# A change to a kernel

A Trainium2 kernel in raw Bass. Each change is traced through the code before it is run; then its result is given, and at the end why.

## The inputs

From the reference program:

~~~python
kernel_name = 'mk_flamingo_gated_d1_seqx_r4_1a95cb'
~~~

The reference program's inputs, by name, type and shape:

~~~text
x: float32 [8, 100, 512]
ctx_1024: float32 [8, 361, 256]
mask_BxS2_bf1: bool [8, 361]
g_xattn: float32 [1]
g_ffn: float32 [1]
L0_xattn_Wq: float32 [512, 2048]
L0_xattn_Wk: float32 [256, 1024]
L0_xattn_Wv: float32 [256, 1024]
L0_xattn_Wo: float32 [2048, 512]
L0_ffn_w_ln1: float32 [512]
L0_ffn_wq: float32 [512, 512]
L0_ffn_bq: float32 [512]
L0_ffn_wk: float32 [512, 512]
L0_ffn_bk: float32 [512]
L0_ffn_wv: float32 [512, 512]
L0_ffn_bv: float32 [512]
L0_ffn_wo: float32 [512, 512]
L0_ffn_w_ln2: float32 [512]
L0_ffn_w_router: float32 [512, 8]
L0_ffn_w_gate_e: float32 [8, 512, 352]
L0_ffn_w_up_e: float32 [8, 512, 352]
L0_ffn_w_down_e: float32 [8, 352, 512]
L0_ffn_w_sh_gate: float32 [512, 1408]
L0_ffn_w_sh_up: float32 [512, 1408]
L0_ffn_w_sh_down: float32 [1408, 512]
L0_ffn_w_sh_eg: float32 [512, 1]
~~~

## The kernel

This version passes the check below. Parts that the changes do not touch are left out, as marked.

~~~python
from contextlib import ExitStack
from itertools import chain
import numpy as np
import concourse.bass as bass
from concourse import mybir
F = mybir.dt.float32
R = mybir.dt.float32r
BF = mybir.dt.bfloat16
U8 = mybir.dt.uint8
U32 = mybir.dt.uint32
I32 = mybir.dt.int32
ALU = mybir.AluOpType
ACT = mybir.ActivationFunctionType
AX = mybir.AxisListType.X
B, T, D = 8, 100, 512
S, C = 361, 256
# ... lines 17 to 19 left out
NE, EI = 8, 352
HB = 4
HT = HB * T
TT = B * T
KD = D // 128
CH = [(0, 128), (128, 128), (256, S - 256)]
NJ = 11
NB = 20
# ... lines 28 to 30 left out
XW = D + NE + 1
TROWS = TT + 128
# ... lines 33 to 39 left out
ROUTE = {"order": 2, ("sg", 0): 5, "picks": 6, ("sg", 1): 8, "pad": 10, "eid": 11, "pos": 12, "idx": 13, "mine": 14}
# ... lines 41 to 58 left out
        self.eng, self.met = eng, {}
    def wait_ge(self, semaphore, value):
        if self.met.get(id(semaphore), 0) < value:
            self.met[id(semaphore)] = value
            self.eng.wait_ge(semaphore, value)
# ... lines 64 to 112 left out
def take(groups, n=None):
    part = groups[:n]
    del groups[:n]
    return [s for g in part for s in g]
# ... lines 117 to 155 left out
def steps_routed(s1, beside):
    part = ("fetch_e",)
    between = [[("scale", b)] for b in range(B)] + [[("srow", 0, i)] for i in range(HB)]
    for i in range(NB + 1):
        if i < NB:
# ... lines 161 to 163 left out
        if i < NB:
            yield from (part, part, ("eu", i))
        yield from take(s1, (i + 1) * beside // (NB + 1) - i * beside // (NB + 1))
        if i + 1 < NB:
            yield ("xt", i + 1)
        if i + 3 < NB:
# ... lines 170 to 175 left out
    yield ("give", NB - 1)
def steps_ffn():
# ... lines 178 to 235 left out
    yield from take(ep, 1)
    yield from take(po, 2)
    yield from take(ep, 1)
    yield from take(po)
    yield ("moe1",)
    s0 = [g for j in range(1, NJ) for g in up_groups(j, 0, j == 1)]
    ep = epilogue_groups(1)
    for _ in range(9):
        yield from take(ep, 1)
        yield from take(s0, 1)
    s0 += down_groups(0)
    for n in (2, 1, 1, 3):
        yield from take(ep, 1)
        yield from take(s0, n)
    yield ("rank",)
    for b in range(B):
        yield ("rows", b)
        yield from take(s0, 1)
        if b >= B - AHEAD["e"]:
            yield ("fetch_e",)
    s1 = s0 + [g for j in range(NJ) for g in up_groups(j, 1)] + down_groups(1)
    yield from take(s1, 4)
    yield ("xload", 0)
    yield ("xload", 1)
# ... lines 260 to 272 stand in the diff
    out = [("k", b0, g) for g in range(3)]
    for i, (b, g) in enumerate(steps):
        if i + 3 < NS:
            out.append(("k", *steps[i + 3]))
        if b == b0 and g < 3:
            out.append(("v", b, 0, g))
        if 3 <= g <= 5:
            out.append(("v", b, 1, g - 3))
        if g == 1 and b > b0:
            out.append(("v", b, 0, 2))
        if b < last and g >= 6:
            out.append(("v", b + 1, 0, g - 6))
        if g == 5 and b + 2 <= last:
            out += [("ct", b + 2, k) for k in range(2)]
    return out
class Plan:
    def __init__(self):
        self.jobs = [attention_jobs(h) for h in range(2)]
        self.job, self.job_bank = {}, {}
        self.job_end = []
        n = 0
        for jobs in self.jobs:
            for at, key in enumerate(jobs):
                self.job[key], self.job_bank[key] = n + 1, 2 + at % 3
# ... lines 297 to 364 left out
    def banks(self):
        empty = {6: ("dve_x1", 7), 7: ("dve_x1", 8)}
        self.bank, self.bank_free = {}, {}
# ... lines 368 to 371 left out
        def use(key, gone):
            nonlocal n
            bank = ring[n % len(ring)]
            self.bank[key], self.bank_free[key] = bank, empty[bank]
            empty[bank] = gone
            n += 1
        for s in self.ffn:
            if s[:2] == ("qk", 1):
                use(s, ("act_f", 8 + s[2] + 1))
            elif s[0] == "vbat":
                use(s, ("dve_v", HB + s[1] + 1))
            elif s[0] == "po":
                use(s, ("act_ytf", s[1] * KD + s[2] + 1))
            elif s[0] == "er":
                use(s, ("dve_x2", s[1] * HB + s[2] + 1))
            elif s[0] == "eh":
                use(s, ("dve_h2", s[1] * HB + s[2] + 1))
            elif s[0] == "elog":
                use(s, ("act_lt", s[1] + 1))
            elif s[0] == "esoft":
                use(s, ("dve_l", s[1] + 1))
            elif s[0] == "moe1":
                empty |= {0: ("act_fe", 32), 1: ("act_fe", 32), 2: ("act_fe", 32), 5: ("act_fe", 32), 3: ("act_ft", 16), 4: ("dve_cx", 8)}
                n, ring = 0, list(range(8))
            elif s[0] == "gate":
                gone = signal("act_th")
                use(s, gone if s[2] else signal("dve_silu"))
            elif s[0] == "up":
                use(s, signal("dve_gu"))
            elif s[0] == "down" and s[3] == 0:
                use(s[:3], ("act_y", s[1] * KD + s[2] + 1))
            elif s[0] == "rank":
                use(s, ("dve_route", ROUTE["pos"]))
            elif s[0] == "xt":
                use(s, ("dve_xe", s[1] + 1))
            elif s[0] == "eg":
                use(s, ("act_et", s[1] + 1))
            elif s[0] == "eu":
                use(s, ("dve_em", s[1] + 1))
            elif s[0] == "ea":
                use(s, ("dve_ea", s[1] + 1))
# ... lines 413 to 419 stand in the diff
            if s[0] == "gate":
                self.tile[s[1:]] = len(self.tile)
def flamingo_kernel(nc, x, ctx_in, mask, g_x, g_f, Wq, Wk, Wv, Wo, w_ln1, wq, b_q, wk, b_k, wv, b_v, wo,
                    w_ln2, w_router, w_gate, w_up, w_down, sh_gate, sh_up, sh_down, sh_eg,
                    c_id, c_causal, c_cos, c_sin, s_x1, s_comb, out):
    top = ExitStack()
    plan = Plan()
    handles = {}
    def sem(name):
        if name not in handles:
            handles[name] = top.enter_context(nc.semaphore(name))
        return handles[name]
    banks = [top.enter_context(nc.psum_tensor(f"bank{i}", [128, 512], F)) for i in range(8)]
    P_ = Region(nc, SB_START)
    ident = P_.place("ident", [128, 128])
    mask8 = P_.place("mask8", [T, B * S], U8)
    anyv = P_.place("anyv", [T, B])
    gx = P_.place("gx", [T, 1])
    gf = P_.place("gf", [T, 1])
    tgx = P_.place("tgx", [T, 1])
    tgf = P_.place("tgf", [T, 1])
    stat = P_.place("stat", [T, B, 6])
    mv = P_.place("mv", [T, B, 2])
    rs = P_.place("rs", [T, B])
# ... lines 444 to 456 left out
    Z = P_.place("Z", [T, B, D])
# ... lines 458 to 483 left out
    XR = C_.place("XR", [T, HB, D])
    X = C_.place("X", [T, HB, D])
    XTh = C_.place("XTh", [128, KD, HT], R)
    XTl = C_.place("XTl", [128, KD, HT], R)
    F_ = Region(nc, ffn0, work0)
# ... lines 489 to 493 left out
    for h in range(2):
        QT[h] = F_.place(f"QT{h}", [128, KD, HT])
        KT[h] = F_.place(f"KT{h}", [128, KD, HT])
        V[h] = F_.place(f"V{h}", [T, HB, D])
# ... lines 498 to 502 left out
    bvb = F_.place("bvb", [T, D])
    after1 = F_.at
    ln2b = F_.place("ln2b", [T, D])
# ... lines 506 to 519 left out
    sg = F_.place("sg", [T, B])
    picks = F_.place("picks", [T, B, NE], BF)
    before = F_.place("before", [T, T], BF)
# ... lines 523 to 532 left out
    weight = F_.place("weight", [128, NB])
    target = F_.place("target", [128, NB], U32)
    spot = F_.place("spot", [128, 1])
    io20 = F_.place("io20", [128, NB, NE])
    past = F_.place("past", [128, NB, NE])
    eidf = F_.place("eidf", [128, NB])
    eid = F_.place("eid", [128, NB], I32)
    E_ = Region(nc, work0 + 4 * (KD * HT + HB * D))
    ln1b = E_.place("ln1b", [T, D])
# ... lines 542 to 559 left out
    yo = D0.ring("yo", 2, [128, D])
    Y = Region(nc, work0 + 4 * KD * HT + 992).place("Y", [128, KD, HT])
# ... lines 562 to 564 left out
    begun = Q_.place("begun", [128, NB, NE])
    metas = Q_.place("metas", [128, NB, NE + 1])
# ... lines 567 to 570 left out
    XB = S1.ring("XB", 2, [128, D])
# ... lines 572 to 575 left out
    sums = Region(nc, half1, after1).place("sums", [T, B, D])
    s_rows = nc.dram_tensor("s_rows", (XROWS, XW), F, kind="Internal").ap()
    s_sum = nc.dram_tensor("s_sum", (TROWS, D), F, kind="Internal").ap()
# ... lines 579 to 612 left out
        elif s[0] in ("gate", "up"):
# ... lines 614 to 629 left out
    def part_shape(u):
        what, _, n = plan.parts[u]
        return (EC[n][1], D) if what == "ed" else (128, 2 * EI)
# ... lines 633 to 637 left out
    def batch_slice(b):
        return slice(b % HB * T, (b % HB + 1) * T)
    def step_index(b, g):
        return b * NKV + g
    def sync_program(eng):
        sp = Waiter(eng)
        fetched = {"x": 0, "f": 0, "e": 0}
        def load(key, pieces):
            r = plan.raw[key]
            if r >= 4:
                name, value = plan.raw_lo[r - 4]
                sp.wait_ge(sem(name), value)
# ... lines 650 to 656 left out
        def key_value_weights(c):
            cs = slice(c % 4 * 256, (c % 4 + 1) * 256)
            load(("kv", c), [(rows4, kpn(Wk if c < 4 else Wv)[:, :, cs])])
        expert = {}
        asked = {"f": 0, "e": 0}
        def load_part():
# ... lines 663 to 667 left out
            if i not in expert:
                sp.wait_ge(sem("dve_route"), ROUTE["eid"])
                expert[i] = eng.value_load(eid[0:1, i:i + 1], min_val=0, max_val=NE - 1)
            if u >= SLOTS["e"]:
                name, value = plan.part_lo[u - SLOTS["e"]]
                sp.wait_ge(sem(name), value)
            else:
                sp.wait_ge(sem("pe_po"), 2 * KD)
            e = bass.ds(expert[i], 1)
            if what == "ed":
                o, rows = EC[n]
                dst, src = eraw[u % 6][0:rows, 0:D], w_down[e, o:o + rows, :].rearrange("e p n -> (e p) n")
            else:
                dst = eraw[u % 6][:, :].rearrange("p (k n) -> p k n", k=2)
                src = expert_in[what][e, :, 2 * n:2 * n + 2, :].rearrange("e p k n -> (e p) k n")
            eng.dma_start(dst, src).then_inc(sem(f"dma_er{u % 6}"), 16)
        def x_load_block(i):
            if i >= 2:
                return
            for b in range(B - 3, B):
                sp.wait_ge(sem(f"dma_sc{row_slot[b]}"), rows_stored[b])
            sp.wait_ge(sem("pe_up"), NJ)
            eng.dma_start(XB[i % 2][:, :], s_rows[i * 128:(i + 1) * 128, 0:D]).then_inc(sem(f"dma_xb{i % 2}"), 16)
        def store(b):
# ... lines 692 to 699 stand in the diff
            n = XROWS // T * XW
            for o in range(0, n, HB * D):
                w = min(HB * D, n - o)
                eng.dma_start(v[:, o:o + w], z[:, 0:w]).then_inc(sem("dma_zero"), 16)
            eng.dma_start(s_sum[TT:TT + 64, :], Z[0:64, HB, :]).then_inc(sem("dma_zero"), 16)
            eng.dma_start(s_sum[TT + 64:TROWS, :], Z[0:64, HB, :]).then_inc(sem("dma_zero"), 16)
        def lay_out_units():
            sp.wait_ge(sem("pe_o"), 2)
            for n, (dst, src) in enumerate(unit_parts):
                if n >= 3:
                    sp.wait_ge(sem(f"dma_unit{n % 3}"), 16 * (n // 3))
                eng.dma_start(dst, src).then_inc(sem(f"dma_unit{n % 3}"), 16)
        for i in (1, 3):
            eng.dma_start(X[:, i, :], x[i]).then_inc(sem(f"dma_x{i}"), 16)
        for name, *a in steps_head():
            if name == "fetch_x":
                fetch("x")
            elif name == "kv":
                key_value_weights(*a)
        zero_rows()
        for _ in range(KD):
            fetch("x")
        lay_out_units()
        for name, *a in steps_mid():
            if name == "fetch_x":
                fetch("x")
        for _ in range(KD):
            fetch("x")
        for name, *a in plan.ffn:
            if name == "fetch_x":
                fetch("x")
            elif name == "fetch":
                for i in range(3):
                    sp.wait_ge(sem(f"dma_unit{i}"), 16 * len(range(i, len(unit_parts), 3)))
                ahead = 3 if fetched["x"] == n_units["x"] else 1
                while fetched["f"] < min(asked["f"] + ahead, n_units["f"]):
                    fetch("f")
                asked["f"] += 1
            elif name == "fetch_e":
                while fetched["e"] < asked["e"] + 5 and fetched["e"] < n_units["e"]:
                    load_part()
# ... lines 741 to 751 stand in the diff
        fetched = {"x": 0, "f": 0, "e": 0}
        own = [0]
        def inverse_root(o, var, eps):
            own[0] += 1
            eng.activation(o, var, ACT.Ln, bias=eps).then_inc(sem("act_own"), 1)
            act.wait_ge(sem("act_own"), own[0])
            return eng.activation(o, o, ACT.Exp, scale=-0.5)
        def fetch(stream):
            u = fetched[stream]
            if u == n_units[stream]:
                return
            fetched[stream] = u + 1
            key = (stream, u)
            r = plan.raw[key]
            act.wait_ge(sem(f"dma_raw{r % 4}"), raw_value[key])
            if u >= SLOTS[stream]:
                name, value = plan.unit_done[stream][u - SLOTS[stream]]
                act.wait_ge(sem(name), value)
            eng.activation(weights(stream, u)[:, 0, :, :], raw[r % 4][:, :, :], ACT.Copy).then_inc(sem("act_w"), 1)
        def fetch_part():
            u = fetched["e"]
            if u == n_units["e"]:
                return
# ... lines 775 to 783 left out
        def key_value_weights(c):
            wh = WKh if c < 4 else WVh
            cs = slice(c % 4 * 256, (c % 4 + 1) * 256)
            r = plan.raw["kv", c]
            act.wait_ge(sem(f"dma_raw{r % 4}"), raw_value["kv", c])
            eng.activation(wh[:, :, cs], rows4(raw[r % 4]), ACT.Copy).then_inc(sem("act_kv"), 1)
# ... lines 790 to 797 left out
        def x_turn(half, i):
            act.wait_ge(sem("pe_xt"), half * HB + i + 1)
            cs = slice(i * T, (i + 1) * T)
            src = turned_rows(half, i)[:, 0:KD * T].rearrange("p (k t) -> p k t", k=KD)
            eng.activation(XTh[:, :, cs], src, ACT.Copy).then_inc(sem("act_xt"), 1)
# ... lines 803 to 807 left out
        def constants():
# ... lines 809 to 811 left out
            eng.dma_start(Z[:, 0, 0:T], c_causal).then_inc(sem("dma_c"), 16)
# ... lines 813 to 836 left out
        def attention(half):
# ... lines 838 to 846 left out
            def v_tile(b, hv, c):
# ... lines 848 to 852 left out
                vs = slice(hv * 512, (hv + 1) * 512)
# ... lines 854 to 919 left out
        def norm1(b):
# ... lines 921 to 923 left out
            eng.dma_start(s_sum[b * T:(b + 1) * T, :], XR[:, b % HB, :]).then_inc(sem("dma_st1"), 16)
# ... lines 925 to 931 left out
        def ffn_constants():
            act.wait_ge(sem("pe_wo"), 32)
            eng.dma_start(bvb[:, :], bass.AP(b_v.tensor, 0, [[0, T], [1, D]])).then_inc(sem("dma_c2"), 16)
            eng.dma_start(ln2b[:, :], bass.AP(w_ln2.tensor, 0, [[0, T], [1, D]])).then_inc(sem("dma_c2"), 16)
# ... lines 936 to 1013 left out
        def down(h, f, c):
# ... lines 1015 to 1019 left out
            if h:
                act.wait_ge(sem("pe_sr"), HB)
            eng.activation(Y[:, f, :], banks[plan.bank["down", h, f]][:, 0:HT], ACT.Copy).then_inc(sem("act_y"), 1)
# ... lines 1023 to 1028 left out
        def x_load_block(i):
            if i == 0:
                for b in range(B - 3, B):
                    act.wait_ge(sem(f"dma_sc{row_slot[b]}"), rows_stored[b])
                src = s_rows[0:NB * 128, D:XW].rearrange("(n p) c -> p n c", p=128)
                eng.dma_start(metas[:, :, :], src).then_inc(sem("dma_meta"), 16)
            if i >= 2:
                act.wait_ge(sem("pe_xe"), i - 1)
                eng.dma_start(XB[i % 2][:, :], s_rows[i * 128:(i + 1) * 128, 0:D]).then_inc(sem(f"dma_xb{i % 2}"), 16)
# ... lines 1038 to 1057 left out
        eng.dma_start(ident[:, :], c_id).then_inc(sem("dma_ident"), 16)
# ... lines 1059 to 1104 left out
        for name, *a in plan.ffn:
# ... lines 1106 to 1109 left out
            elif name == "ln1":
                act.wait_ge(sem("pe_o"), 2 * NS)
                eng.dma_start(ln1b[:, :], bass.AP(w_ln1.tensor, 0, [[0, T], [1, D]])).then_inc(sem("dma_ln1"), 16)
# ... lines 1113 to 1163 left out
    def vector_program(eng):
# ... lines 1165 to 1171 left out
        def stt(o, a, scalar, b, op0, op1):
            return eng.scalar_tensor_tensor(out=o, in0=a, scalar=scalar, in1=b, op0=op0, op1=op1)
# ... lines 1174 to 1197 left out
        def key_value_weights(c):
            wh, wl = (WKh, WKl) if c < 4 else (WVh, WVl)
            cs = slice(c % 4 * 256, (c % 4 + 1) * 256)
            dve.wait_ge(sem("act_kv"), c + 1)
            low(wl[:, :, cs], rows4(raw[plan.raw["kv", c] % 4]), wh[:, :, cs]).then_inc(sem("dve_kv"), 1)
# ... lines 1203 to 1207 left out
        def x_norm(half, i):
            b = half * HB + i
            dve.wait_ge(sem("act_root"), b + 1)
            eng.tensor_scalar(X[:, i, :], X[:, i, :], mv[:, b, 0:1], rs[:, b:b + 1], ALU.subtract,
                              ALU.mult).then_inc(sem("dve_norm"), 1)
        def x_turn(half, i):
            dve.wait_ge(sem("act_xt"), half * HB + i + 1)
            cs = slice(i * T, (i + 1) * T)
            src = turned_rows(half, i)[:, 0:KD * T].rearrange("p (k t) -> p k t", k=KD)
            low(XTl[:, :, cs], src, XTh[:, :, cs]).then_inc(sem("dve_xt"), 1)
# ... lines 1218 to 1228 left out
        def attention(half):
# ... lines 1230 to 1235 left out
            def v_tile(b, hv, c):
                n = CH[c][1]
                vs = slice(hv * 512, (hv + 1) * 512)
# ... lines 1239 to 1252 left out
            for i in range(NS + 3):
                live = i < NS
                b, g = steps[i] if live else (None, None)
                if live:
                    t = half * NS + i
                    m = mx[t % 3]
                    if g == 0:
                        chained(eng.tensor_scalar(mb[:, :], mask8[:, b * S:(b + 1) * S], 1.0, BIG, ALU.subtract, ALU.mult))
# ... lines 1261 to 1263 left out
                    for h in range(2):
                        dve.wait_ge(sem("pe_s"), 2 * t + h + 1)
                        eng.tensor_tensor_reduce(SC[t % 3][:, h, :], banks[h][0:T, 0:S], mb[:, :], 1.0, -3.0e38, ALU.add,
                                                 ALU.max, m[:, 0, h:h + 1]).then_inc(sem("dve_s"), 1)
                    dve.wait_ge(sem("dve_s"), 2 * t + 2)
                    eng.tensor_scalar(m[:, 1, :], m[:, 0, :], -XS, None, ALU.mult).then_inc(sem("dve_nmx"), 1)
# ... lines 1270 to 1289 left out
                if i >= 3:
# ... lines 1291 to 1294 left out
                    at = slice(2 * go, 2 * go + 2)
# ... lines 1296 to 1301 left out
        def resid(b):
# ... lines 1303 to 1307 left out
            stt(XR[:, i, :], banks[6 + i % 2][0:T, :], tgx[:, 0:1], XR[:, i, :], ALU.mult, ALU.add).then_inc(sem("dve_x1"), 1)
# ... lines 1309 to 1311 left out
        def norm1(b):
# ... lines 1313 to 1315 left out
            eng.tensor_scalar(Z[:, b, :], XR[:, b % HB, :], mv[:, b, 0:1], rs[:, b:b + 1], ALU.subtract,
                              ALU.mult).then_inc(sem("dve_z"), 1)
            stt(ms[:, b:b + 1], mv[:, b, 1:2], rs[:, b:b + 1], rs[:, b:b + 1], ALU.mult, ALU.mult).then_inc(sem("dve_ms1"), 1)
        def row(b):
# ... lines 1320 to 1324 left out
            stt(HR[b % 3][:, 0:D], Z[:, b, :], rz[:, b:b + 1], ln1b[:, :], ALU.mult, ALU.mult).then_inc(sem("dve_row"), 1)
# ... lines 1326 to 1330 left out
        def rope(h, n):
# ... lines 1332 to 1336 left out
            chained(eng.tensor_tensor(by_batch(p[:, 1, :]), by_batch(p[:, 1, :]), sin4, ALU.mult))
            dve.wait_ge(sem("pool_cos"), at + 1)
            dst = QT[h] if n < 4 else KT[h]
            eng.tensor_tensor(dst[:, n % 4, :], p[:, 1, :], p[:, 2, :], ALU.add).then_inc(sem("dve_rope"), 1)
        def v_row(k):
            if k < KD - 1:
                return
            for i in range(HB):
                dve.wait_ge(sem("pe_fv"), HB * k + i + 1)
                dve.wait_ge(sem("dma_c2"), 32)
                eng.tensor_tensor(V[0][:, i, :], banks[i][0:T, :], bvb[:, :], ALU.add).then_inc(sem("dve_v"), 1)
        def v_add(i):
            dve.wait_ge(sem("pe_fv"), HB * KD + i + 1)
            eng.tensor_tensor(V[1][:, i, :], banks[plan.bank["vbat", i]][0:T, :], bvb[:, :], ALU.add).then_inc(sem("dve_v"), 1)
# ... lines 1351 to 1357 left out
        def self_attention(n):
# ... lines 1359 to 1373 left out
            if 0 <= u < 32:
# ... lines 1375 to 1378 left out
                eng.tensor_tensor(p[:, :, :], p[:, :, :], r4, ALU.mult).then_inc(sem("dve_fp"), 1)
            if n + 1 < 32:
                f_max(n + 1)
        def er(h, i):
# ... lines 1383 to 1385 left out
            eng.tensor_tensor(Z[:, b, :], banks[plan.bank["er", h, i]][0:T, :], Z[:, b, :], ALU.add).then_inc(sem("dve_x2"), 1)
            dve.wait_ge(sem("dve_x2"), b + 1)
            chained(eng.bn_stats(stat[:, b, :], Z[:, b, :]))
            chained(eng.bn_aggr(mvz[:, b, :], stat[:, b, :]))
            stt(ms[:, b:b + 1], mvz[:, b, 0:1], mvz[:, b, 0:1], mvz[:, b, 1:2], ALU.mult, ALU.add).then_inc(sem("dve_ms2"), 1)
# ... lines 1391 to 1393 left out
        def erms(h, i):
# ... lines 1395 to 1401 left out
            stt(HR[n % 3][:, 0:D], Z[:, b, :], rz[:, b:b + 1], ln2b[:, :], ALU.mult, ALU.mult).then_inc(sem("dve_rms"), 1)
# ... lines 1403 to 1416 left out
        def choose(src, sel):
            chained(eng.tensor_reduce(r1[:, 2, :], src[:, :, :], AX, ALU.max))
            chained(eng.tensor_tensor(sel, src[:, :, :], wide(2), ALU.is_equal))
            chained(eng.tensor_tensor(sel, sel, io8[:, :, :], ALU.mult))
# ... lines 1421 to 1424 left out
        def etop1(h):
            dve.wait_ge(sem("act_pe"), h + 1)
            chained(eng.tensor_reduce(r1[:, 0, :], pr[:, :, :], AX, ALU.add))
            chained(eng.reciprocal(r1[:, 1, :], r1[:, 0, :]))
            chained(eng.tensor_tensor(pr[:, :, :], pr[:, :, :], wide(1), ALU.mult))
            choose(pr, half_of(sel1, h))
            chained(stt(w8[:, :, :], half_of(sel1, h), -4.0, pr[:, :, :], ALU.mult, ALU.add))
        def etop2(h):
            s1, s2 = half_of(sel1, h), half_of(sel2, h)
            choose(w8, s2)
            eng.tensor_tensor(half_of(picks, h), s1, s2, ALU.add).then_inc(sem("dve_route"), 1)
            chained(eng.tensor_tensor(w8[:, :, :], s1, s2, ALU.add))
            stt(half_of(share, h), pr[:, :, :], tgf[:, 0:1], w8[:, :, :], ALU.mult, ALU.mult).then_inc(sem("dve_route"), 1)
            dve.wait_ge(sem("act_sg"), h + 1)
            gs, c = half_of(sg, h), 0.5 if h else 0.25
            chained(eng.tensor_scalar(gs, L[:, :, NE], c, c, ALU.mult, ALU.add))
            eng.tensor_scalar(gs, gs, tgf[:, 0:1], None, ALU.mult).then_inc(sem("dve_route"), 1)
# ... lines 1442 to 1448 left out
        def rank():
# ... lines 1450 to 1454 left out
            chained(eng.tensor_reduce(cnt[:, 0, :], bank[:, B * NE:2 * B * NE].rearrange("p (b e) -> p e b", e=NE), AX, ALU.add))
            n7 = cnt[:, 0, :].rearrange("p (e o) -> p e o", o=1).broadcast_to([128, NE, 7])
            chained(eng.tensor_tensor(over[:, :, :], n7, thr[:, :, :], ALU.is_gt))
            chained(eng.tensor_reduce(cnt[:, 1, :], over[:, :, :], AX, ALU.add))
            chained(eng.tensor_tensor(part8[:, :, :], low8[:, :, :], row8(1), ALU.mult))
            chained(eng.tensor_reduce(cnt[:, 2, :], part8[:, :, :], AX, ALU.add))
            chained(eng.tensor_tensor(past[:, :, :], io20[:, :, :], row8(2, NB), ALU.is_ge))
            chained(eng.tensor_reduce(eidf[:, :], past[:, :, :], AX, ALU.add))
# ... lines 1463 to 1465 left out
            eng.scalar_tensor_tensor(out=pos[:, :, :], in0=row8(3, B, T), scalar=128.0, in1=ranks, op0=ALU.mult,
                                     op1=ALU.add).then_inc(sem("dve_route"), 1)
            dve.wait_ge(sem("dve_route"), ROUTE["pos"])
            for c, s in enumerate((sel1, sel2)):
                chained(eng.tensor_tensor(mine[:, :, :], pos[:, :, :], s[:, :, :], ALU.mult))
                chained(eng.tensor_reduce(posf[:, c, :], mine[:, :, :], AX, ALU.add))
            eng.tensor_copy(idx[:, :, :], posf[:, :, :]).then_inc(sem("dve_route"), 1)
            chained(eng.tensor_tensor(begun[:, :, :], io20[:, :, :], row8(3, NB), ALU.is_ge))
            eng.tensor_tensor(begun[:, :, :], begun[:, :, :], past[:, :, :], ALU.subtract).then_inc(sem("dve_route"), 1)
        def rows(b):
# ... lines 1476 to 1480 left out
            dve.wait_ge(sem("dve_route"), ROUTE["sg", 1])
            dve.wait_ge(sem("pool_const"), CONST["orders"])
            eng.tensor_copy(HR[n % 3][:, D:D + NE], share[:, b, :]).then_inc(sem("dve_rows"), 1)
            eng.tensor_copy(HR[n % 3][:, D + NE:XW], token[:, b:b + 1]).then_inc(sem("dve_rows"), 1)
            stt(HR[n % 3][:, 0:D], Z[:, b, :], rz[:, b:b + 1], ln2b[:, :], ALU.mult, ALU.mult).then_inc(sem("dve_rows"), 1)
        def meta():
# ... lines 1487 to 1489 left out
            chained(eng.tensor_scalar(eidf[:, :], tok, 0.0, spot[:, 0:1], ALU.is_equal, ALU.mult))
            stt(target[:, :], eidf[:, :], -1.0, tok, ALU.add, ALU.add).then_inc(sem("dve_meta"), 1)
            chained(eng.tensor_tensor(begun[:, :, :], metas[:, :, 0:NE], begun[:, :, :], ALU.mult))
            eng.tensor_reduce(weight[:, :], begun[:, :, :], AX, ALU.add).then_inc(sem("dve_meta"), 1)
        def gate(j, h):
# ... lines 1495 to 1499 left out
            stt(tm, tm, 1.0, bank[:, 0:HT], ALU.add, ALU.mult).then_inc(sem("dve_silu"), 1)
        def up(j, h):
# ... lines 1502 to 1507 left out
            eng.tensor_tensor(tm, bank[:, 0:HT], tm, ALU.mult).then_inc(sem("dve_gu"), 1)
        def hidden(j, h):
            n = plan.tile[j, h]
            dve.wait_ge(sem("act_hd"), n + 1)
            low(HDl[:, j, :], TM[n % 2][:, :], HDh[:, j, :]).then_inc(sem("dve_hd"), 1)
        def x_block(i):
            dve.wait_ge(sem("act_xe"), i + 1)
            low(flat(XTel[i % 2]), banks[plan.bank["xt", i]][:, :], flat(XTeh[i % 2])).then_inc(sem("dve_xe"), 1)
        def expert_up(i):
            dve.wait_ge(sem("pe_eu"), i + 1)
            dve.wait_ge(sem("act_et"), i + 1)
            te, bank = TE[i % 2][:, 0:EI], banks[plan.bank["eu", i]]
            eng.tensor_tensor(te, bank[:, 0:EI], te, ALU.mult).then_inc(sem("dve_em"), 1)
        def expert_turn(i):
            dve.wait_ge(sem("act_ea"), i + 1)
            low(flat(ATl[i % 2]), banks[plan.bank["ea", i]][:, 0:3 * 128], flat(ATh[i % 2])).then_inc(sem("dve_ea"), 1)
        def scale(b):
            dve.wait_ge(sem("dve_rows"), 3 * B)
            eng.tensor_scalar(Z[:, b, :], Z[:, b, :], tgf[:, 0:1], None, ALU.mult).then_inc(sem("dve_zf"), 1)
        def shared_row(h, i):
            b = h * HB + i
            dve.wait_ge(sem("pe_sr"), b + 1)
            dve.wait_ge(sem("dve_zf"), B)
            dve.wait_ge(sem("dve_route"), ROUTE["sg", h])
# ... lines 1532 to 1538 stand in the diff
            if b < HB:
                dve.wait_ge(sem("dve_sr"), b + 1)
            eng.tensor_tensor(Z[:, b, :], Z[:, b, :], sums[:, b, :], ALU.add).then_inc(sem("dve_fin"), 1)
        for name, *a in steps_head():
            if name == "x_stat":
                x_stat(*a)
            elif name == "x_norm":
                x_norm(*a)
            elif name == "x_turn":
                x_turn(*a)
            elif name == "ct":
                early_ct(*a)
            elif name == "q":
                q_tile(*a)
            elif name == "kv":
                key_value_weights(*a)
            elif name == "any":
                any_valid(*a)
        attention(0)
        for name, *a in steps_mid():
            if name == "x_load":
                dve.wait_ge(sem("pe_o"), NS)
            elif name == "x_stat":
                x_stat(*a)
# ... lines 1563 to 1576 left out
        for name, *a in plan.ffn:
# ... lines 1578 to 1615 left out
                dve.wait_ge(sem("dve_rope"), 16)
            elif name == "moe1":
                dve.wait_ge(sem("pe_po"), 2 * KD)
            elif name == "gate":
                gate(*a)
            elif name == "up":
                up(*a)
            elif name == "hidden":
                hidden(*a)
            elif name == "rank":
                rank()
            elif name == "rows":
                rows(*a)
            elif name == "fetch_e":
                fetch_part()
            elif name == "xt":
                x_block(*a)
                if a == [1]:
                    meta()
            elif name == "eu":
                expert_up(*a)
            elif name == "ea":
                expert_turn(*a)
            elif name == "scale":
# ... lines 1640 to 1645 stand in the diff
        pool = Waiter(eng)
        fetched = {"x": 0, "f": 0, "e": 0}
        def fetch(stream):
            u = fetched[stream]
            if u == n_units[stream]:
                return
            fetched[stream] = u + 1
            if plan.lo[stream, u][0] == "pool_w":
                w = weights(stream, u)
                pool.wait_ge(sem("act_w"), plan.hi[stream, u])
                eng.tensor_tensor(w[:, 1, :, :], raw[plan.raw[stream, u] % 4][:, :, :], f32(w[:, 0, :, :]),
                                  ALU.subtract).then_inc(sem("pool_w"), 1)
        def fetch_part():
            u = fetched["e"]
            if u == n_units["e"]:
                return
            fetched["e"] = u + 1
            if plan.part_lo[u][0] == "pool_e":
                rows, n = part_shape(u)
                w, (name, value) = weights("e", u), plan.part_hi[u]
                pool.wait_ge(sem(name), value)
                eng.tensor_tensor(w[0:rows, 1, 0:n], eraw[u % 6][0:rows, 0:n], f32(w[0:rows, 0, 0:n]),
                                  ALU.subtract).then_inc(sem("pool_e"), 1)
        def attention(half):
# ... lines 1670 to 1673 left out
            for i in range(NS + 3):
                if 1 <= i <= NS:
# ... lines 1676 to 1680 left out
                    for h in range(2):
                        sc = SC[t % 3][:, h, :]
                        eng.tensor_scalar(sc, sc, m[:, 3, h:h + 1], anyv[:, b:b + 1], ALU.mult,
                                          ALU.mult).then_inc(sem("pool_p"), 1)
                if i in WO_AT:
                    fetch("x")
        def ffn_constants():
# ... lines 1688 to 1696 left out
            eng.iota(io20[:, :, :], [[1, NB], [0, NE]], base=0, channel_multiplier=0,
# ... lines 1698 to 1701 left out
                     allow_small_or_imprecise_dtypes=True).then_inc(sem("pool_const"), 1)
        def router_split():
            pool.wait_ge(sem("dma_wr"), 32)
            eng.tensor_copy(WRh[:, :, :], WR[:, :, :]).then_inc(sem("pool_const"), 1)
            pool.wait_ge(sem("pool_const"), CONST["split"] - 1)
            eng.tensor_tensor(WRl[:, :, :], WR[:, :, :], f32(WRh[:, :, :]), ALU.subtract).then_inc(sem("pool_const"), 1)
        def rope(h, n):
            at = 8 * h + n
            p = PQ[at % 2]
            pool.wait_ge(sem("act_f"), at + 1)
            cos4 = cosT[:, :, :].broadcast_to([128, HB, T])
            eng.tensor_tensor(by_batch(p[:, 2, :]), by_batch(p[:, 0, :]), cos4, ALU.mult).then_inc(sem("pool_cos"), 1)
        def rows(b):
            pool.wait_ge(sem("dve_route"), ROUTE["idx"])
            pool.wait_ge(sem("dma_zero"), 16 * 9)
            pool.wait_ge(sem("dve_rows"), 3 * (b + 1))
            for c in range(2):
                eng.indirect_dma_start(s_rows, bass.IndirectOffsetOnAxis(ap=idx[:, c, b:b + 1], axis=0), HR[(2 * B + b) % 3][:, :],
                                       None).then_inc(sem(f"dma_sc{row_slot[b]}"), 16)
        def give(i):
            pool.wait_ge(sem("act_ey"), i + 1)
            pool.wait_ge(sem("dve_meta"), 2)
            pool.wait_ge(sem("dma_st1"), 16 * B)
            if i:
# ... lines 1726 to 1736 stand in the diff
        for ct in CTh + CTl:
            eng.memset(f32(ct[:, :, S:SP]), 0.0).then_inc(sem("pool_const"), 1)
        for name, *a in steps_head():
            if name == "fetch_x":
                fetch("x")
            elif name == "causal":
                pool.wait_ge(sem("dma_c"), 128)
                pool.wait_ge(sem("dma_ident"), 16)
                eng.tensor_scalar(causb[:, 0, :], Z[:, 0, 0:T], -1.0, None, ALU.mult).then_inc(sem("pool_const"), 1)
                eng.tensor_scalar(bqn[:, :], bqc[:, :], -FS, None, ALU.mult).then_inc(sem("pool_const"), 1)
                eng.tensor_copy(identb[:, :], ident[0:T, 0:T]).then_inc(sem("pool_const"), 1)
        attention(0)
        for name, *a in steps_mid():
            if name == "fetch_x":
                fetch("x")
        attention(1)
        pool.wait_ge(sem("pe_o"), 2 * NS)
        for name, *a in plan.ffn:
            if name == "fetch_x":
                fetch("x")
            elif name == "fetch":
                fetch("f")
            elif name == "ffn_constants":
                ffn_constants()
            elif name == "router_split":
                router_split()
            elif name == "rope":
                rope(*a)
            elif name == "moe0":
                pool.wait_ge(sem("pe_po"), KD)
                pool.wait_ge(sem("dve_rope"), 16)
            elif name == "moe1":
                pool.wait_ge(sem("pe_po"), 2 * KD)
            elif name == "fetch_e":
                fetch_part()
            elif name == "rows":
# ... lines 1773 to 1780 stand in the diff
        def mm(o, a, b, start, stop):
            return eng.matmul(o, a, b, start=start, stop=stop, skip_group_check=True)
        def mm3(o, ah, al, bh, bl, first, last):
            mm(o, ah, bh, first, False)
            mm(o, ah, bl, False, False)
            return mm(o, al, bh, False, last)
        def unit(stream):
            u = used[stream]
            used[stream] = u + 1
            name, value = plan.lo[stream, u]
            pe.wait_ge(sem(name), value)
            return weights(stream, u)
        def x_turn(half, i):
            n = half * HB + i
            if half and i >= 2:
                pe.wait_ge(sem("dve_xt"), n - 1)
            elif half and i == 0:
                pe.wait_ge(sem("dve_j"), plan.job_end[0])
            elif half:
                pe.wait_ge(sem("dve_pt"), 2 * NS)
            pe.wait_ge(sem("dve_norm"), n + 1)
            pe.wait_ge(sem("dma_ident"), 16)
            for k in range(KD):
                e = eng.transpose(turned_rows(half, i)[:, k * T:(k + 1) * T], X[:, i, k * 128:(k + 1) * 128], ident[0:T, 0:T])
# ... lines 1805 to 1815 left out
        def turn_context(b, k, bank):
            for c, (o, n) in enumerate(CH):
                e = eng.transpose(bank[:, o:o + n], craw[0:n, c, k * 128:(k + 1) * 128], ident[0:n, 0:n])
# ... lines 1819 to 1831 left out
        def attention(half):
# ... lines 1833 to 1849 left out
            def k_tile(b, g):
                gs = slice(g * 128, (g + 1) * 128)
# ... lines 1852 to 1856 left out
            def v_tile(b, hv, c):
                o, n = CH[c]
                vs = slice(hv * 512, (hv + 1) * 512)
# ... lines 1860 to 1872 left out
            for i in range(NS + 3):
# ... lines 1874 to 1885 left out
                if 2 <= i <= NS + 1:
# ... lines 1887 to 1893 left out
                    for c, (o, n) in enumerate(CH):
                        for h in range(2):
                            dst = banks[5][:, (2 * c + h) * T:(2 * c + h + 1) * T] if c < 2 else banks[6][0:n, h * T:(h + 1) * T]
                            e = eng.transpose(dst, SC[t % 3][:, h, o:o + n], ident[0:T, 0:T])
# ... lines 1898 to 1908 left out
                if i >= 3:
                    bo, go = steps[i - 3]
                    t = half * NS + i - 3
                    gs = slice(go * 128, (go + 1) * 128)
# ... lines 1913 to 1941 left out
        def resid(b):
# ... lines 1943 to 1950 left out
            for f in range(KD):
                e = eng.transpose(banks[6 + i % 2][0:T, f * 128:(f + 1) * 128], YT[:, f, i * T:(i + 1) * T], ident[:, :])
            e.then_inc(sem("pe_rows"), 1)
        def turn(b):
# ... lines 1955 to 1961 left out
            for k in range(KD):
                e = eng.transpose(banks[4 + b % 2][:, k * T:(k + 1) * T], HR[b % 3][:, k * 128:(k + 1) * 128], ident[0:T, 0:T])
            e.then_inc(sem("pe_ht"), 1)
        def free_bank(key):
            name, value = plan.bank_free[key]
            pe.wait_ge(sem(name), value)
            return banks[plan.bank[key]]
        def qk(h, n):
            w = unit("f")
            pe.wait_ge(sem("dve_ht"), HB * (h + 1))
            if h:
                bank = free_bank(("qk", h, n))
# ... lines 1974 to 1982 left out
        def v_row(k):
            w = unit("f")
            wh, wl = flat(w[:, 0, :, :]), flat(w[:, 1, :, :])
            for i in range(HB):
# ... lines 1987 to 1989 left out
                ts = slice(i * T, (i + 1) * T)
                mm3(banks[i][0:T, :], HTh[0][:, k, ts], HTl[0][:, k, ts], wh, wl, k == 0, k == KD - 1).then_inc(sem("pe_fv"), 1)
        v_units = []
        def v_batch(i):
# ... lines 1994 to 1996 left out
            bank = free_bank(("vbat", i))
            ts = slice(i * T, (i + 1) * T)
# ... lines 1999 to 2004 left out
        def f_scores(q, pair):
            h, b = divmod(q, HB)
            bs = slice(b * T, (b + 1) * T)
# ... lines 2008 to 2017 left out
            for c in range(4):
                for i in strips:
                    ps = slice(32 * i, 32 * i + 32)
# ... lines 2021 to 2038 left out
        def self_attention(n):
            u = n - 3
            if 0 <= u < 32:
# ... lines 2042 to 2051 left out
                for c in range(4):
                    e = eng.transpose(banks[3 + u % 2][0:T, c * T:(c + 1) * T], PF[u % 4][:, c, :], ident[0:T, 0:T])
# ... lines 2054 to 2063 left out
        def po(h, m):
            w = unit("f")
            pe.wait_ge(sem("dve_cx"), HB * (h + 1))
            bank = free_bank(("po", h, m))
# ... lines 2068 to 2070 left out
        def er(h, i):
            pe.wait_ge(sem("act_ytf"), KD * (h + 1))
            bank = free_bank(("er", h, i))
            for f in range(KD):
                e = eng.transpose(bank[0:T, f * 128:(f + 1) * 128], YTf[:, f, i * T:(i + 1) * T], ident[:, :])
            e.then_inc(sem("pe_er"), 1)
        def eh(h, i):
            n = B + h * HB + i
            bank = free_bank(("eh", h, i))
            pe.wait_ge(sem("dve_rms"), h * HB + i + 1)
            for k in range(KD):
                e = eng.transpose(bank[:, k * T:(k + 1) * T], HR[n % 3][:, k * 128:(k + 1) * 128], ident[0:T, 0:T])
            e.then_inc(sem("pe_eh"), 1)
        def elog(h):
            bank = free_bank(("elog", h))
# ... lines 2086 to 2090 left out
        def esoft(h):
            bank = free_bank(("esoft", h))
            pe.wait_ge(sem("act_lt"), h + 1)
            for i in range(HB):
                e = eng.transpose(bank[0:T, i * 10:i * 10 + 10], LT[:, i * T:(i + 1) * T], ident[0:10, 0:10])
            e.then_inc(sem("pe_rt"), 1)
        def gate_up(name, j, h):
            w = unit("f")
            bank = free_bank((name, j, h))
# ... lines 2100 to 2103 left out
        def down(h, f, c):
            w = unit("f")
            key = ("down", h, f)
            bank = free_bank(key) if c == 0 else banks[plan.bank[key]]
# ... lines 2108 to 2113 left out
        def rank():
            bank = free_bank(("rank",))
# ... lines 2116 to 2132 left out
        def x_block(i):
            bank = free_bank(("xt", i))
            pe.wait_ge(sem(f"dma_xb{i % 2}"), 16 * (i // 2 + 1))
            v = XB[i % 2].rearrange("s (p k) -> s k p", k=KD)
            for k in range(KD):
                e = eng.transpose(bank[:, k * 128:(k + 1) * 128], v[:, k, :], ident[:, :])
            e.then_inc(sem("pe_xe"), 1)
        def expert_in_(name, i):
            bank = free_bank((name, i))
            pe.wait_ge(sem("dve_xe"), i + 1)
            xh, xl = XTeh[i % 2], XTel[i % 2]
            for half in range(2):
                w = part()
                for kk in range(2):
                    k, cs = 2 * half + kk, slice(kk * EI, (kk + 1) * EI)
                    e = mm3(bank[:, 0:EI], xh[:, k, :], xl[:, k, :], w[:, 0, cs], w[:, 1, cs], k == 0, k == KD - 1)
            e.then_inc(sem("pe_" + name), 1)
        def expert_turn(i):
            bank = free_bank(("ea", i))
            pe.wait_ge(sem("dve_em"), i + 1)
            for c in range(3):
                e = eng.transpose(bank[:, c * 128:(c + 1) * 128], TE[i % 2][:, c * 128:(c + 1) * 128], ident[:, :])
            e.then_inc(sem("pe_ea"), 1)
        def expert_down(i):
            bank = free_bank(("ed", i))
            pe.wait_ge(sem("dve_ea"), i + 1)
            for c, (_, n) in enumerate(EC):
                w = part()
                e = mm3(bank[:, :], ATh[i % 2][0:n, c, :], ATl[i % 2][0:n, c, :], w[0:n, 0, 0:D], w[0:n, 1, 0:D], c == 0, c == 2)
# ... lines 2162 to 2171 stand in the diff
                x_turn(*a)
            elif name == "ct":
                early_ct(*a)
            elif name == "q":
                q_tile(*a)
        attention(0)
        for name, *a in steps_mid():
            if name == "wo":
                wo_tile(*a)
            elif name == "x_turn":
                x_turn(*a)
            elif name == "ct":
                early_ct(*a)
            elif name == "q":
                q_tile(*a)
            elif name == "resid":
                resid(*a)
        attention(1)
        for name, *a in plan.ffn:
            if name == "wo":
                wo_tile(*a)
            elif name == "turn":
                turn(*a)
            elif name == "resid":
# ... lines 2196 to 2203 left out
                self_attention(*a)
            elif name == "po":
                po(*a)
            elif name == "er":
                er(*a)
            elif name == "eh":
                eh(*a)
            elif name == "elog":
                elog(*a)
            elif name == "esoft":
                esoft(*a)
            elif name in ("gate", "up"):
                gate_up(name, *a)
            elif name == "down":
                down(*a)
            elif name == "rank":
                rank()
            elif name == "xt":
                x_block(*a)
            elif name in ("eg", "eu"):
                expert_in_(name, *a)
            elif name == "ea":
                expert_turn(*a)
            elif name == "ed":
# ... lines 2228 to 2233 stand in the diff
        def _(eng):
            sync_program(eng)
        @block.scalar
        def _(eng):
            scalar_program(eng)
        @block.vector
        def _(eng):
            vector_program(eng)
        @block.gpsimd
        def _(eng):
            pool_program(eng)
        @block.tensor
        def _(eng):
            tensor_program(eng)
_INS = ['x', 'ctx_1024', 'mask_BxS2_bf1', 'g_xattn', 'g_ffn', 'L0_xattn_Wq', 'L0_xattn_Wk', 'L0_xattn_Wv',
        'L0_xattn_Wo', 'L0_ffn_w_ln1', 'L0_ffn_wq', 'L0_ffn_bq', 'L0_ffn_wk', 'L0_ffn_bk', 'L0_ffn_wv',
        'L0_ffn_bv', 'L0_ffn_wo', 'L0_ffn_w_ln2', 'L0_ffn_w_router', 'L0_ffn_w_gate_e', 'L0_ffn_w_up_e',
        'L0_ffn_w_down_e', 'L0_ffn_w_sh_gate', 'L0_ffn_w_sh_up', 'L0_ffn_w_sh_down', 'L0_ffn_w_sh_eg']
def _constants():
    ident = np.eye(128, dtype=np.float32)
    causal = np.where(np.tril(np.ones((T, T), bool)), np.float32(0), np.float32(-BIG)).astype(np.float32)
    inv = (np.float32(1.0) / np.power(np.float32(1.0e6), np.arange(0, FD, 2, dtype=np.float32) / np.float32(FD))).astype(np.float32)
    ang = (np.arange(T, dtype=np.float32)[:, None] * inv[None, :]).astype(np.float32)
# ... lines 2257 to 2260 left out
    return {'c_id': ident, 'c_causal': causal, 'c_cos': np.ascontiguousarray(np.tile(cos, (4, 1))),
            'c_sin': np.ascontiguousarray(np.tile(sin, (4, 1)))}
def kernel(**inputs):
# ... lines 2264 to 2278 left out
    for name, shape in (("s_x1", (B, T, D)), ("s_comb", (2, NE + 1, HT))):
        args.append(nc.dram_tensor(name, shape, F, kind="Internal").ap())
    args.append(nc.dram_tensor("out_0_dram", (B, T, D), F, kind="ExternalOutput").ap())
# ... lines 2282 to 2284 left out
~~~

## The check

Each version is built for the chip and then run in the instruction-level simulator with its race detector on. The run must end, and the outputs must be finite and agree with the reference within bounds. A version can fail by a data race, a semaphore race, a deadlock, NaN or inf, wrong values, a read of memory that it has not written, or a refusal by the build. The simulator fills memory that was never written with NaN and refuses most reads of bytes that still belong to an earlier tile.

## Change 1, to the kernel above

~~~diff
--- before.py
+++ after.py
@@ -260,13 +260,17 @@
     yield ("xt", 0)
     yield ("xload", 2)
     yield from steps_routed(s1, len(s1) - 10)
+    yield from take(s1, len(s1) - 3)
     yield ("sums",)
-    yield from take(s1, len(s1) - 3)
     for b in range(B):
         yield ("final", b)
-    yield from take(s1)
+    yield from take(s1, 1)
     for i in range(HB):
         yield ("srow", 1, i)
+        if i % 2:
+            yield from take(s1, 1)
+    for i in range(HB):
+        yield ("slast", i)
 def attention_jobs(half):
     b0, last = half * HB, half * HB + HB - 1
     steps = [(b, g) for b in range(b0, b0 + HB) for g in range(NKV)]
@@ -413,7 +417,7 @@
             elif s[0] == "ed":
                 use(s, ("act_ey", s[1] + 1))
             elif s[0] == "srow":
-                use(s, ("dve_sr", s[1] * HB + s[2] + 1))
+                use(s, ("dve_sr", s[1] * 2 * HB + s[2] + 1))
     def gates(self):
         self.tile = {}
         for s in self.ffn:
@@ -692,8 +696,13 @@
             if b < HB:
                 sp.wait_ge(sem("dve_fin"), b + 1)
             else:
-                sp.wait_ge(sem("dve_sr"), b + 1)
+                sp.wait_ge(sem("dve_sr"), HB + b + 1)
             eng.dma_start(out[b], Z[:, b, :]).then_inc(sem("dma_out"), 16)
+        def load_sums():
+            sp.wait_ge(sem("dma_add"), 16 * NB)
+            for k in range(B // 2):
+                src = s_sum[k * 2 * T:(k + 1) * 2 * T, :].rearrange("(b t) d -> t b d", t=T)
+                eng.dma_start(sums[:, 2 * k:2 * k + 2, :], src).then_inc(sem(f"dma_sum{k}"), 16)
         def zero_rows():
             sp.wait_ge(sem("pool_const"), CONST["zero"])
             v, z = s_rows.rearrange("(p r) d -> p (r d)", p=T), flat(Z[:, HB:B, :])
@@ -741,11 +750,13 @@
                 asked["e"] += 1
             elif name == "xload":
                 x_load_block(*a)
-            elif name == "srow" and a[0] == 1:
-                if a[1] == 0:
+            elif name == "sums":
+                load_sums()
+            elif name == "slast":
+                if a[0] == 0:
                     for b in range(HB):
                         store(b)
-                store(HB + a[1])
+                store(HB + a[0])
         sp.wait_ge(sem("dma_out"), 16 * B)
     def scalar_program(eng):
         act = Waiter(eng)
@@ -1532,7 +1543,14 @@
             if h:
                 dve.wait_ge(sem("dve_fin"), B)
             bank = banks[plan.bank["srow", h, i]]
-            stt(Z[:, b, :], bank[0:T, :], sg[:, b:b + 1], Z[:, b, :], ALU.mult, ALU.add).then_inc(sem("dve_sr"), 1)
+            cs = slice(0, 3 * 128 if h else D)
+            stt(Z[:, b, cs], bank[0:T, cs], sg[:, b:b + 1], Z[:, b, cs], ALU.mult, ALU.add).then_inc(sem("dve_sr"), 1)
+        def shared_last(i):
+            b, cs = HB + i, slice(3 * 128, D)
+            dve.wait_ge(sem("pe_sr"), 2 * HB + i + 1)
+            dve.wait_ge(sem("dve_fin"), B)
+            bank = banks[plan.bank["srow", 1, i]]
+            stt(Z[:, b, cs], bank[0:T, cs], sg[:, b:b + 1], Z[:, b, cs], ALU.mult, ALU.add).then_inc(sem("dve_sr"), 1)
         def final(b):
             dve.wait_ge(sem(f"dma_sum{b // 2}"), 16)
             dve.wait_ge(sem("dve_zf"), B)
@@ -1640,6 +1658,8 @@
                 scale(*a)
             elif name == "srow":
                 shared_row(*a)
+            elif name == "slast":
+                shared_last(*a)
             elif name == "final":
                 final(*a)
     def pool_program(eng):
@@ -1726,11 +1746,6 @@
                 pool.wait_ge(sem("dma_add"), 16 * i)
             eng.indirect_dma_start(s_sum, bass.IndirectOffsetOnAxis(ap=target[:, i:i + 1], axis=0), yo[i % 2][:, :], None,
                                    compute_op=ALU.add).then_inc(sem("dma_add"), 16)
-        def load_sums():
-            pool.wait_ge(sem("dma_add"), 16 * NB)
-            for k in range(B // 2):
-                src = s_sum[k * 2 * T:(k + 1) * 2 * T, :].rearrange("(b t) d -> t b d", t=T)
-                eng.dma_start(sums[:, 2 * k:2 * k + 2, :], src).then_inc(sem(f"dma_sum{k}"), 16)
         eng.memset(Z[:, HB:B, :], 0.0).then_inc(sem("pool_const"), 1)
         eng.memset(eps1[:, :], 1e-5).then_inc(sem("pool_const"), 1)
         eng.memset(eps2[:, :], 1e-6).then_inc(sem("pool_const"), 1)
@@ -1773,8 +1788,6 @@
                 rows(*a)
             elif name == "give":
                 give(*a)
-            elif name == "sums":
-                load_sums()
     def tensor_program(eng):
         pe = Waiter(eng)
         used = {"x": 0, "f": 0, "e": 0}
@@ -2162,10 +2175,15 @@
             e.then_inc(sem("pe_ed"), 1)
         def shared_row(h, i):
             bank = free_bank(("srow", h, i))
-            pe.wait_ge(sem("act_y"), KD * (h + 1))
-            for f in range(KD):
+            n = KD - h
+            pe.wait_ge(sem("act_y"), KD * h + n)
+            for f in range(n):
                 e = eng.transpose(bank[0:T, f * 128:(f + 1) * 128], Y[:, f, i * T:(i + 1) * T], ident[:, :])
             e.then_inc(sem("pe_sr"), 1)
+        def shared_last(i):
+            f, bank = KD - 1, banks[plan.bank["srow", 1, i]]
+            pe.wait_ge(sem("act_y"), 2 * KD)
+            eng.transpose(bank[0:T, f * 128:(f + 1) * 128], Y[:, f, i * T:(i + 1) * T], ident[:, :]).then_inc(sem("pe_sr"), 1)
         pe.wait_ge(sem("pool_const"), CONST["pad"])
         for name, *a in steps_head():
             if name == "x_turn":
@@ -2228,6 +2246,8 @@
                 expert_down(*a)
             elif name == "srow":
                 shared_row(*a)
+            elif name == "slast":
+                shared_last(*a)
     with top:
         block = top.enter_context(nc.Block())
         @block.sync
~~~

### Trace

1. The hunks, in order.
- Steps: `("sums",)` moves after `take(s1, len(s1) - 3)`; the last three `s1` groups are spread among the `("srow", 1, i)` steps; four `("slast", i)` steps follow.
- `banks()`: the release value of an `srow` bank becomes `("dve_sr", s[1] * 2 * HB + s[2] + 1)`.
- Sync `store`: batches 4..7 need `dve_sr >= HB + b + 1`; `load_sums` (`dma_add`, `s_sum`, `sums`, `dma_sum0..3`) arrives on sync.
- Sync dispatch: `sums` loads, `slast` stores.
- Vector `shared_row` covers columns 0:384 for h=1; new `shared_last` covers 384:512 of `Z` and the bank.
- Vector dispatch of `slast`.
- Pool loses `load_sums`, then its dispatch.
- PE `shared_row` does `KD - h` transposes; new `shared_last` does f=3 (`Y`, `act_y`, `pe_sr`).
- PE dispatch of `slast`.

2. The new tail. Call the last three `s1` groups A, B, C. `steps_routed` takes at most `len(s1) - 10` groups, and `take(s1, len(s1) - 3)` leaves exactly three. Order: sums, final 0..7, A, srow(1,0), srow(1,1), B, srow(1,2), srow(1,3), C, slast 0..3. `down_groups` is left out. `s1` ends with `down_groups(1)`, `Y[:, f, :]` is written per f with `act_y`, and the passing code needed `act_y >= 8` after all groups.

3. Does PE stall on `act_y` in srow(1,0)? With n = 3 it needs `act_y >= KD*1 + 3 = 7`, the copy of ("down",1,2). PE has then issued everything up to A, but not B or C. If the f=2 copy were in B or C, PE would block ahead of the matmuls that feed it. `down(h, f, c)` has several c steps per f, with the bank taken at `s[3] == 0`. With f=3 made of two or three chunk groups, f=2 lies at or before A. The grouping lines are left out, so this stays open. `shared_last` needs `act_y >= 8`, issued after C, and ACT's condition `pe_sr >= HB` is met by srow(0,3). That one closes.

4. Counts of `pe_sr` and `dve_sr`. PE: srow(0,0..3) give 1..4, srow(1,0..3) give 5..8, slast 0..3 give 9..12. Vector `shared_row` needs `b + 1` = 5..8; `shared_last` needs `2*HB + i + 1` = 9..12. Vector increments `dve_sr` in the same order: 1..4, 5..8, 9..12. `store(4)` needs 4+4+1 = 9 and `store(7)` needs 12; both match slast 0 and 3. The bank release for h=1 is 8+i+1 = 9..12, for h=0 it is i+1 = 1..4. The counts agree.

5. Does the later release block the ring? After `moe1` the ring is `list(range(8))`. From srow(1,0) on, the uses are the four srow steps and at most one or a few `down` c=0 steps in B and C. A deadlock needs a use eight places after srow(1,0) and before slast 0. At most three srow uses and the banks of two groups lie between, and a `down` group with c>0 takes none. The ring does not wrap onto an srow(1,i) bank.

6. PE `shared_last(i)` against vector `shared_row(1, i)` on one bank. PE writes `bank[0:T, 384:512]` of `banks[plan.bank["srow", 1, i]]`. Its only condition is `pe.wait_ge(sem("act_y"), 2 * KD)`; it does not call `free_bank`. Vector reads `bank[0:T, 0:384]` of that same bank in `stt(Z[:, b, cs], bank[0:T, cs], ...)`, after `pe_sr >= b+1`, `dve_zf`, `dve_route` and `dve_fin >= 8`. Is there a chain from that read (`dve_sr` = 5+i) to the PE write?
- PE conditions on `dve_sr` come only from `free_bank`, with values 1..4 or 9..12. By step 5, no 9..12 value is used before slast.
- ACT's f=3 copy depends on PE's down matmuls and `pe_sr >= 4` in the printed lines; five lines of `down` are left out.
- `unit("f")` in B and C waits on `plan.lo`, which may be a vector increment. A vector `fetch` step in B would come after srow(1,0) and srow(1,1) in vector's order, and one in C after all four. The weights of C's own `down` step must be split before use; whether that split sits after srow(1,3) in vector's stream is in lines left out. Fetches run ahead of use by design, and `fetch` returns at `u == n_units[stream]`, so a late split is unlikely.
The printed lines give no order, at least for i = 2 and 3.

7. Is the overlap a conflict when the columns differ? The Trainium skill, "PSUM — Partial Sum Buffer", states that a TensorE write and a VectorE read on one bank and quadrant collide whether they touch the same bytes or disjoint columns, and that PSUM is to be guarded by bank and quadrant, not by address. Both accesses cover partitions 0..99. Vector's `shared_row(1, i)` is also held by `dve_fin >= 8`, which hangs on the `sums` loads behind `dma_add >= 320`. PE can therefore reach slast while vector has not yet read columns 0:384. This is a PSUM bank conflict with no ordering semaphore.

8. Vector `shared_last(i)` on `Z`. It reads and writes `Z[:, b, 384:512]`, last written by `final(b)`; `dve_fin >= B` covers that. `shared_row(1, i)` touches 0:384 only, so the two are disjoint. Its bank read follows `pe_sr >= 9+i`. PE's next transpose, slast i+1, goes to another bank. `store(HB+i)` at 9+i also follows the earlier increment 5+i on the in-order vector queue.

9. `Y` reads. srow(1,i) reads `Y[:, 0:3, ...]` after `act_y >= 7`; ACT's f=3 copy writes `Y[:, 3, :]`, other bytes. slast reads f=3 after 8. No overlap remains.

10. `load_sums` on sync. It is a plain fp32 DRAM to SBUF copy, legal there; `dma_sum{k}` gets one DMA each. `dma_add >= 320` follows all 20 chained `give` DMAs, each behind `dma_st1 >= 128`. Does blocking sync starve weight loads? `sums` now comes after most groups; the `give` steps need `load_part` loads, all issued inside `steps_routed`, earlier in sync's stream. Fetches for A, B, C come after the block and are only delayed. The removed pool conditions: `sums` overlays the region from `half1`; `dma_add` follows `act_ey`, PE's expert work and so self-attention of half 1. Vector's `rope` and `v_add` writes feed that attention, so they precede it too.

11. Weighing. The semaphore counts, `Z` and `Y` close on printed lines; the ring and the moved load rest in part on lines left out. The `act_y >= 7` stall in step 3 depends on unprinted grouping and no printed line shows it. The unordered pair in steps 6 and 7 stands on every schedule: PE's transpose into columns 384:512 and vector's read of columns 0:384 of the same srow bank. The forecast is a PSUM bank conflict reported as a data race; a pass would need a hidden vector-to-PE chain after srow(1,3).

Verdict before the run: it fails with a data race (chance of passing: 27 in 100).

### Result

The version failed with a data race.

~~~text
PsumBankConflict: PSUM bank conflict (core 0): PE WRITE(bank5) and the earlier DVE READ(bank5) both use PSUM bank 5, partitions 0-31, and nothing orders them: the earlier instruction is DVE instruction #1447 and engine PE is only synchronized with DVE instructions through #1438.
Prior Instruction I-6794 : DVE TensorScalarPtr wait:S[dve_fin]>=8 out=[dt.float32@Z_75_set+2048:[[4096, 100], [1, 384]]] in=[dt.float32@bank5_set:[[512, 100], [1, 384]], dt.float32@sg_146_set+4:[[8, 100], [1, 1]], dt.float32@Z_75_set+2048:[[4096, 100], [1, 384]]] op0=AluOpType.mult reverse0=False op1=AluOpType.add reverse1=False apply_transpose=False is_tensor_scalar_addr=False is_scalar_tensor_tensor=True is_tensor_tensor_scan=False negate_second_output=False  update:S[dve_sr]++1
Current Instruction I-14173 :  PE Matmult wait:S[act_y]>=8 out=[dt.float32@bank5_set+384:[[512, 100], [1, 128]]] in=[dt.float32@ident_49_set:[[128, 128], [1, 128]], dt.float32@Y_197_set+1200:[[1600, 128], [1, 100]]] start_tensor_calc=True stop_tensor_calc=True is_transpose=True tile_size=(128, 128) tile_position=(0, 0)  update:S[pe_sr]++1
~~~

## Trying a fix

Steps 6 and 7 found this fault. The message shows PE's slast 0 (bank5+384, `act_y` >= 8) against DVE #1447, `shared_row(1, 0)`, while PE is synchronized only through #1438. PE's `shared_last(i)` must wait for `dve_sr` >= HB + i + 1.

~~~diff
--- before.py
+++ after.py
@@ -2183,4 +2183,5 @@
         def shared_last(i):
             f, bank = KD - 1, banks[plan.bank["srow", 1, i]]
+            pe.wait_ge(sem("dve_sr"), HB + i + 1)
             pe.wait_ge(sem("act_y"), 2 * KD)
             eng.transpose(bank[0:T, f * 128:(f + 1) * 128], Y[:, f, i * T:(i + 1) * T], ident[:, :]).then_inc(sem("pe_sr"), 1)
~~~

The wait orders each of the four late transposes after the vector read of columns 0:384 of its bank. Vector's `shared_row(1, i)` needs only `pe_sr` 5 to 8, already given, and `dve_fin`, so no cycle appears. The run reached slast, so step 3's stall did not occur. What remains is a fault hidden behind this one, likely around the moved `sums` load, whose overlaid region has users in left-out lines. Chance of passing: 86 in 100.

The patched version passed the check.

The run confirms that the vector-to-PE wait was what change 1 lacked; the patched version was not run on a chip. The patch cures the fault: each late transpose now comes after its bank's vector read, and so also after the `final` steps that this read waits for. A separate bank through `free_bank` would also do. "needs only `pe_sr` 5 to 8 [...] and `dve_fin`" is false: `dve_zf` and `dve_route` are waited on too. The patched run ended, so the new wait closes no cycle. The fault feared around `sums` was a guess at left-out lines.

## Why change 1 failed

The rule comes from the Trainium skill, "PSUM — Partial Sum Buffer": two engines on one bank and quadrant need an order, disjoint columns included. In the original kernel all four transposes preceded the `pe_sr` increment the read waited for, and later writes went through `free_bank`.

On a chip, by that page, an overlap in time raises `PSUM_COLLISION` (status 1004) and mostly gives the reader wrong data (not run).

The trace in hindsight. Steps 6 and 7 decided it. Step 6 claimed the gap "at least for i = 2 and 3" and left a vector-to-PE chain open on left-out fetch lines; the message shows no such chain even for i = 0.

Step 10 is false in "all issued inside `steps_routed`": `("fetch_e",)` is also yielded in the `rows` loop, still ahead of `sums`, so its conclusion stands. Its sentence that the fetches for A, B and C come after the block overlooks `ahead = 3`: sync loads units ahead of their use, so some of those loads can precede the block. How many rests on the left-out groups, and the passing run shows that none was starved.

Steps 3 and 5 rested on the unprinted `down_groups`. PE reached I-14173, so neither the `act_y >= 7` wait nor a ring wrap blocked it, and the patched version keeps that wait.

To carry over. When the filling of a PSUM bank is split so that another engine reads the first columns early, check that the later PE write into the same bank and quadrant waits for that read or goes to a bank of its own; disjoint columns give no protection.
